# A change to a kernel

A Trainium2 kernel in raw Bass. Each change is traced through the code before it is run; then its result is given, and at the end why.

## The inputs

From the reference program:

~~~python
kernel_name = 'mk_adj_preln_d1_adj_r2_a1c786'
_drawn_inputs = setup_inputs
def setup_inputs(seed: int=0):
    np.random.seed(seed)
    _w = jnp.asarray
    def _rec_inputs():
        import jax
        import jax.numpy as jnp
        _gk = jax.random.key(seed)
        x = -0.0005207 + 1.001 * jax.random.normal(jax.random.fold_in(_gk, 1), (8, 1024, 64), jnp.float32)
        _a = jax.random.bernoulli(jax.random.fold_in(_gk, 2), 0.0078125, (8, 1024, 1024))
        adj = _a.astype(jnp.int32)
        return (x, adj)
    x, adj = _rec_inputs()
    def _L0_gnn_setup():
        import jax, jax.numpy as jnp
        import numpy as np
        B, M, D, H, NBT = (128, 128, 64, 8, 5)
        NEG_SLOPE = 0.2
        key = jax.random.key(seed)
        ks = jax.random.split(key, 10)
        s = 1.0 / np.sqrt(D)
        sp = 1.0 / np.sqrt(D * H)
        return {'atom_embeddings': jax.random.normal(ks[0], (B, M, D), dtype=jnp.float32), 'edges': jax.random.randint(ks[1], (B, M, M), 0, NBT, dtype=jnp.int32), 'Wq': jax.random.normal(ks[2], (D, D * H), dtype=jnp.float32) * s, 'bq': jnp.zeros((D * H,), dtype=jnp.float32), 'Wk': jax.random.normal(ks[3], (D, D * H), dtype=jnp.float32) * s, 'bk': jnp.zeros((D * H,), dtype=jnp.float32), 'Wv': jax.random.normal(ks[4], (D, D * H), dtype=jnp.float32) * s, 'bv': jnp.zeros((D * H,), dtype=jnp.float32), 'edge_bias': jax.random.normal(ks[5], (NBT, H), dtype=jnp.float32) * 0.1, 'Wp': jax.random.normal(ks[6], (D * H, D), dtype=jnp.float32) * sp, 'bp': jnp.zeros((D,), dtype=jnp.float32)}
    _L0_gnn_all = _L0_gnn_setup()
    _L0_gnn_in = {k: v for k, v in _L0_gnn_all.items() if k in ('Wq', 'bq', 'Wk', 'bk', 'Wv', 'bv', 'edge_bias', 'Wp', 'bp')}
    del _L0_gnn_all
    return {'x': x, 'adj': adj, 'L0_gnn_Wq': _L0_gnn_in['Wq'], 'L0_gnn_bq': _L0_gnn_in['bq'], 'L0_gnn_Wk': _L0_gnn_in['Wk'], 'L0_gnn_bk': _L0_gnn_in['bk'], 'L0_gnn_Wv': _L0_gnn_in['Wv'], 'L0_gnn_bv': _L0_gnn_in['bv'], 'L0_gnn_edge_bias': _L0_gnn_in['edge_bias'], 'L0_gnn_Wp': _L0_gnn_in['Wp'], 'L0_gnn_bp': _L0_gnn_in['bp']}
def setup_inputs(seed=0):
    import zlib
    import numpy as np
    out = dict(_drawn_inputs(seed))
    spreads = {'L0_gnn_bq': (0.0, 0.8),
     'L0_gnn_bk': (0.0, 0.8),
     'L0_gnn_bv': (0.0, 0.1),
     'L0_gnn_bp': (0.0, 0.1)}
    factors = {'L0_gnn_edge_bias': 6.929}
    for name, (base, spread) in spreads.items():
        noise = np.random.default_rng([zlib.crc32(name.encode()), seed]).standard_normal(out[name].shape)
        drawn = base * np.exp(spread * noise) if base else spread * noise
        out[name] = jnp.asarray(drawn.astype(out[name].dtype))
    for name, factor in factors.items():
        out[name] = (out[name] * factor).astype(out[name].dtype)
    return out
~~~

## The kernel

This version passes the check below. Parts that the changes do not touch are left out, as marked.

~~~python
from contextlib import ExitStack
import concourse.bass as bass
from concourse import mybir
ALU = mybir.AluOpType
ACT = mybir.ActivationFunctionType
AX_X = mybir.AxisListType.X
F32 = mybir.dt.float32
F32R = mybir.dt.float32r
BF16 = mybir.dt.bfloat16
I32 = mybir.dt.int32
P = 128
NEG = -(2.0 ** 100)
# ... lines 13 to 15 left out
def preln_graph_attention(nc, x, adj, Wq, bq, Wk, bk, Wv, bv, edge_bias, Wp, bp, out):
    B, M, D = x.shape
    H = edge_bias.shape[1]
    assert (D, H, M, B % 2) == (64, 8, 1024, 0)
    TILES = B * M // P
    TPG = M // P
    MT = TPG // 2
    BLK = MT * P
    PAIRS = H // 2
# ... lines 25 to 27 left out
    CAP = 32
    SLOTS = TPG * CAP
# ... lines 30 to 38 stand in the diff
    out_blocks = out.rearrange("b (k t p) d -> (b k) p t d", p=P, t=MT)
    adj_tiles = adj.rearrange("b (t p) n -> (b t) p n", p=P)
    with ExitStack() as ctx, ExitStack() as prep, ExitStack() as fast:
        def sb(name, shape, dt=F32, stack=ctx):
            return stack.enter_context(nc.sbuf_tensor(name, shape, dt))
        def sem(name):
            return ctx.enter_context(nc.semaphore(name))
        ident = sb("ident", [P, P])
        q_bias = sb("q_bias", [P, H])
        u_rep = sb("u_rep", [P, 2, H, GQ], F32R)
        head_const = sb("head_const", [P, H])
        out_const = sb("out_const", [P, D])
        kind_bias = sb("kind_bias", [P, 5, H])
# ... lines 52 to 56 left out
        stage = sb("stage", [P, 2, M], F32R, prep)
        x_sq = sb("x_sq", [P, 2, TPG, D], F32, prep)
# ... lines 59 to 65 stand in the diff
        vecs = sb("vecs", [P, B * D], F32, fast)
        mask_rows = sb("mask_rows", [P, 2, GPT, SLOTS], BF16, fast)
# ... lines 68 to 77 left out
        adj_bf = sb("adj_bf", [P, 2, M], BF16, fast)
        adj_t = sb("adj_t", [P, 2, TPG, P], F32R, fast)
# ... lines 80 to 89 stand in the diff
        groups = sb("groups", [P, GPT], BF16, fast)
        lower = sb("lower", [P, P], BF16, fast)
# ... lines 92 to 94 left out
        same_h = sb("same_h", [P, H], F32, fast)
# ... lines 96 to 109 left out
        den = sb("den", [P, H], F32, fast)
        den_inv = sb("den_inv", [P, H], F32, fast)
        alone = sb("alone", [P, 1], F32, fast)
# ... lines 113 to 121 left out
        vp_hi = sb("vp_hi", [P, H * D], F32R)
        vp_lo = sb("vp_lo", [P, H * D], F32R)
# ... lines 124 to 152 left out
        bank = [ctx.enter_context(nc.psum_tensor(f"bank{i}", [P, 1024 if i < 2 else 512], F32)) for i in range(6)]
# ... lines 154 to 156 left out
        misc = bank[5]
        halves4 = [score_banks[i // 2][:, 512 * (i % 2):512 * (i % 2) + 512] for i in range(4)]
        row_bank, turned_bank, t_bank, m_bank = halves4
        o_part, nat_bank, adj_bank, q_bank = turn_banks[0][:, 0:256], turn_banks[1], o_bank, misc
# ... lines 161 to 168 left out
        consts_ready = sem("consts_ready")
# ... lines 170 to 192 left out
        adj_ready = sem("adj_ready")
        a_turned = sem("a_turned")
        adj_copied = sem("adj_copied")
        cnt_done = sem("cnt_done")
        cnt_ready = sem("cnt_ready")
# ... lines 198 to 217 left out
        vec_done = sem("vec_done")
# ... lines 219 to 227 left out
        probs_ready = sem("probs_ready")
        nat_done = sem("nat_done")
# ... lines 230 to 235 stand in the diff
        den_inv_ready = sem("den_inv_ready")
        alone_ready = sem("alone_ready")
        vec_added = sem("vec_added")
        sum_steps = sem("sum_steps")
        summed = sem("summed")
# ... lines 241 to 254 left out
        def tile(b, s, lag):
            return every(b, s, lag, 4)
        def piece(b, s, lag, count, stride=1):
# ... lines 258 to 288 left out
        def later(count, least=1):
            return not isinstance(count, int) or count >= least
# ... lines 291 to 293 left out
        def dense_programs():
            UNITS = 2 * H * MT
            A, Y, TURN, SUM, EXP = 3, 4, 5, 5, 6
            PV, DEN_INV, O_COPY, ROWS, NORM, ADD = 15, 18, 22, 24, 25, 26
# ... lines 298 to 324 left out
            den_ready = sem("d_den_ready")
            pv_done = sem("d_pv_done")
            o_copied = sem("d_o_copied")
# ... lines 328 to 332 left out
            v_weights = sem("d_v_weights")
# ... lines 334 to 455 left out
            def dense_tensor(pe):
# ... lines 457 to 491 left out
                def project_v(b, i):
                    heads = slice(256 * (i % TPG // 4), 256 * (i % TPG // 4) + 256)
# ... lines 494 to 519 left out
                def weigh_v(b, p, s):
                    if s == 0:
                        pe.wait_ge(probs_ready, 16 * (2 * PAIRS * b + p) + 16)
                        if later(2 * PAIRS * b + p, 1):
                            pe.wait_ge(o_copied, 2 * PAIRS * b + p)
# ... lines 525 to 532 left out
                def step(b, k):
# ... lines 534 to 549 left out
                    if p is not None and runs(b, k - ROWS):
                        free_misc(b, k)
                        pe.wait_ge(o_copied, 2 * PAIRS * b + p + 1)
# ... lines 553 to 569 left out
            def dense_scalar(act):
                main_path_done(act)
                nc.scalar.activation(g_parts[0:D, :].rearrange("p (h d) -> p h d", h=H), g_hi[0:D, :, 0, :].bitcast(F32),
                                     ACT.Copy).then_inc(q_weights, 1)
# ... lines 574 to 581 stand in the diff
                    for a in range(2):
                        rows = slice(D * a, D * a + D)
                        nc.scalar.activation(qt[0:D, k // 8 % 2, a, :], misc[rows, :], ACT.Identity,
                                             bias=q_bias[rows, 2 * c + a:2 * c + a + 1]).then_inc(q_hi, 1)
                def copy_v(b, i):
# ... lines 587 to 590 left out
                    nc.scalar.activation(vproj[:, t:t + 2, c:c + 2, :],
                                         misc[:, :].rearrange("p (t c d) -> p t c d", t=2, c=2), ACT.Copy)\
# ... lines 593 to 603 left out
                def sum_exp(b, k):
                    u = UNITS * b + k
                    p, a, mt = k // 8, k // MT % 2, k % MT
                    if k % 8 == 0 and later(2 * PAIRS * b + p, 2):
                        act.wait_ge(den_ready, 2 * PAIRS * b + p - 1)
# ... lines 609 to 632 left out
                graphs()
            def dense_vector(dve):
# ... lines 635 to 643 stand in the diff
                    consts = head_const[:, :].unsqueeze(2).to_broadcast([P, H, MT])
                    for half in range(2):
                        dst = d_beta[:, bass.ds(UNITS * g + UNITS // 2 * half, UNITS // 2)]\
                            .rearrange("p (h t) -> p h t", h=H)
                        t = slice(MT * half, MT * half + MT)
                        nc.vector.tensor_tensor(dst, parts[:, 0, :, t], consts, ALU.add).then_inc(beta_parts, 1)
                        dve.wait_ge(beta_parts, 2 * g + half + 1)
                        nc.vector.tensor_tensor(dst, parts[:, 1, :, t], dst, ALU.add).then_inc(beta_ready, 1)
                def q_lo_part(b, k, a):
                    c = k // 8 % PAIRS
                    rows = slice(D * a, D * a + D)
# ... lines 655 to 658 left out
                def kind_biases(b, k, t):
# ... lines 660 to 663 left out
                    for i, kind in enumerate((2, 3, 4)):
                        if later(n + 2 * i, 1):
                            dve.wait_ge(kind_steps, n + 2 * i + 1 if i else n)
                        nc.vector.tensor_scalar(share, masks[:, t, :], float(kind), kind_bias[:, kind, head:head + 1],
                                                ALU.is_equal, ALU.mult).then_inc(kind_steps, 1)
                        dve.wait_ge(kind_steps, n + 2 * i + 2)
                        nc.vector.tensor_tensor(unit_bias, unit_bias, share, ALU.add).then_inc(kind_steps, 1)
                    dve.wait_ge(kind_steps, n + 7)
                def take_scores(b, k):
# ... lines 673 to 682 left out
                    nc.vector.tensor_tensor_reduce(d_w[:, k % 8, :], score_banks[k % 2][:, :],
                                                   d_w[:, k % 8, :], 0.25, LEAST,
                                                   ALU.add, ALU.max, d_wmax[:, k % 8:k % 8 + 1]).then_inc(scores_taken, 1)
                def step(b, k):
# ... lines 687 to 690 left out
                    if two:
# ... lines 692 to 694 left out
                        nc.vector.scalar_tensor_tensor(d_shift_neg[:, cols], d_wmax[:, cols], -5.0, beta_two,
                                                       ALU.mult, ALU.subtract).then_inc(neg_ready, 1)
                    if runs(b, k):
                        take_scores(b, k)
                    if two:
                        dve.wait_ge(neg_ready, n + 1)
                        nc.vector.scalar_tensor_tensor(d_shift[:, cols], d_wmax[:, cols], -1.0, d_shift_neg[:, cols],
                                                       ALU.mult, ALU.min).then_inc(shift_ready, 1)
                    if runs(b, k - Y):
                        i = (k - Y) % 8
                        dve.wait_ge(a_ready, UNITS * b + k - Y + 1)
# ... lines 706 to 725 left out
                    if p is not None and runs(b, k - DEN_INV):
# ... lines 727 to 729 left out
                        nc.vector.reciprocal(d_den_inv[:, :], d_den[:, p % 2].rearrange("p t a -> p (t a)"))\
                            .then_inc(den_ready, 1)
                    p = every(k, NORM, 8)
                    if p is not None and runs(b, k - NORM):
                        dve.wait_ge(o_rows, 2 * PAIRS * b + p + 1)
                        dve.wait_ge(den_ready, 2 * PAIRS * b + p + 1)
# ... lines 736 to 755 left out
        def _(sp):
# ... lines 757 to 759 left out
            def load_adj(b, t):
                if later(TPG * b + t, 2):
                    sp.wait_ge(adj_ready, TPG * b + t - 1)
# ... lines 763 to 767 left out
            def store_out(b, half):
                sp.wait_ge(summed, TPG * b + MT * half + MT)
                sp.dma_start(out_blocks[bass.ds(2 * b + half, 1)]
                             .rearrange("a p t d -> p (a t) d"), x_res[:, half]).then_inc(out_done[half], 16)
            def move_masks(b, t):
                par, before = t % 2, MT * b + t // 2
                whole = mask_store[par, 0:GPT * P * SLOTS].rearrange("(g q s) -> q g s", q=P, s=SLOTS)
                own = mask_store[par].rearrange("(g r s) -> r g s", r=P + GQ, s=SLOTS)[0:GQ]
                sp.wait_ge(mask_copied, 4 * (TPG * b + t) + 4)
                if later(before):
                    sp.wait_ge(mask_in[par], 16 * H * before)
                sp.dma_start(whole, mask_own[:, par].rearrange("p g t j -> p g (t j)")).then_inc(mask_stored[par], 16)
                if later(before):
                    sp.wait_ge(scores_taken, 8 * (TPG * b + t) - 8)
# ... lines 782 to 787 stand in the diff
            def load_natural(g, f):
                sp.dma_start(h_nl[:, 2 * f:2 * f + 2, :].bitcast(F32),
                             nl_store[bass.ds(TPG * g + 2 * f, 2)].rearrange("t p d -> p t d")).then_inc(nl_in[f], 16)
            def step(b, s):
                t = tile(b, s, LOAD)
                if t is not None and later(TPG * b + t, 2):
                    load_adj(b, t)
                g = every(b, s, LOAD, PPG)
                if g is not None and later(b + g):
                    if later(b + g, 2):
                        sp.wait_ge(q_lo_ready, 32 * (b + g) - 31)
                    load_stack(b + g)
# ... lines 800 to 805 stand in the diff
                    if last[1] == 0:
                        sp.wait_ge(col_sums, b + 1)
                    load_natural(b + 1, last[1])
                t = tile(b, s, OUT)
# ... lines 810 to 828 left out
            sp.dma_start(kind_bias[:, :, :].rearrange("p k h -> p (k h)"),
                         edge_bias.rearrange("(a k) h -> a (k h)", a=1).to_broadcast([P, 5 * H])).then_inc(kinds_landed, 16)
# ... lines 831 to 849 left out
        def _(pool):
            nc.gpsimd.memset(ident[:, :], 0.0).then_inc(ident_zero, 1)
            pool.wait_ge(ident_zero, 1)
            nc.gpsimd.affine_select(out=ident[:, :], in_=ident[:, :], compare_op=ALU.not_equal, fill=1.0, base=0,
# ... lines 854 to 858 left out
            nc.gpsimd.tensor_scalar(counts_to[:, :], counts_int[:, :], 1.0, 0.0, ALU.mult, ALU.add).then_inc(consts_ready, 1)
            nc.gpsimd.affine_select(out=lower[:, :], in_=lower[:, :], compare_op=ALU.is_ge, fill=0.0, base=0,
                                    pattern=[[1, P]], channel_multiplier=-1).then_inc(consts_ready, 1)
# ... lines 862 to 877 stand in the diff
            def add_heads(b, t):
                n, row = TPG * b + t, x_res[:, t // MT % 2, t % MT, :]
                pool.wait_ge(proj_taken, 2 * n + 2)
                pool.wait_ge(vec_added, n + 1)
                for i, heads in enumerate((4, 2, 1)):
                    if i:
                        pool.wait_ge(sum_steps, 3 * n + i)
                    nc.gpsimd.tensor_tensor(o_all[:, 0:heads, :], o_all[:, 0:heads, :], o_all[:, heads:2 * heads, :], ALU.add)\
                        .then_inc(sum_steps, 1)
                pool.wait_ge(sum_steps, 3 * n + 3)
                nc.gpsimd.tensor_tensor(row, row, o_all[:, 0, :], ALU.add).then_inc(summed, 1)
# ... lines 889 to 926 left out
        def _(pe):
# ... lines 928 to 932 left out
            pe.transpose(turn_banks[1][:, 256:268], vec_rows, ident[0:12, 0:12]).then_inc(w_turned, 1)
# ... lines 934 to 936 left out
            both = slice(0, D), slice(D, P)
            for a, rows in enumerate(both):
# ... lines 939 to 946 left out
                sums = (o_bank, misc)[a][:, 0:PAIRS]
# ... lines 948 to 954 left out
            def turn_graph(g):
                pe.wait_ge(nl_lo, g + 1)
                for j in range(2 * g, 2 * g + 2):
                    if j >= 2:
                        pe.wait_ge(stack_copied, j - 1)
                    for i in range(MT):
                        last = pe.transpose(halves4[j % 2][:, P * i:P * i + P],
                                            natural_of(g)[:, MT * (j % 2) + i, :].bitcast(F32), ident[:, :])
                    last.then_inc(nl_turned, 1)
            turn_graph(0)
# ... lines 965 to 976 stand in the diff
            def q_bank_uses(b, s):
                t = tile(b, s, RANK)
                if t is not None:
                    yield val_ready, TPG * b + t + 1
                due = beta_piece(b, s, BETA)
                if due is not None:
                    yield beta_picked, 2 * (b + due[0]) + due[1] + 1
                due = q_piece(b, s, QFILL)
                if due is not None:
                    yield q_lo_ready, 8 * (4 * b + due[0]) + 2 * due[1] + 2
# ... lines 987 to 992 left out
            def free(uses, b, s, i):
                past = list(uses(b, s))[:i]
                while not past and s > 0:
                    s -= 1
                    past = list(uses(b, s))
                if past:
                    pe.wait_ge(*past[-1])
# ... lines 1000 to 1056 left out
            def weigh(b, p):
# ... lines 1058 to 1060 left out
                if later(n):
                    pe.wait_ge(o_copied, n)
                for u in range(2):
                    for k in range(2):
                        last = pe.matmul(o_part[0:D + 1, P * u:P * u + P], nat_sb[:, t % 2, p % 4 * 2 + u, k, :],
                                         pt[:, p % 2, u, k, :], start=(k == 0), stop=(k == 1))
                last.then_inc(pv_done, 1)
            def turn_adj(b, t, s):
                pe.wait_ge(adj_ready, TPG * b + t + 1)
                free(adj_bank_uses, b, s, 0)
                for k in range(TPG):
                    last = pe.transpose(adj_bank[:, :].bitcast(BF16)[:, P * k:P * k + P], adj_bf[:, t % 2, P * k:P * k + P],
                                        ident_bf[:, :])
                last.then_inc(a_turned, 1)
            def count(b, t, s):
                free(adj_bank_uses, b, s, 0)
                for k in range(TPG):
                    last = pe.matmul(adj_bank[:, GPT * k:GPT * k + GPT], adj_bf[:, t % 2, P * k:P * k + P], groups[:, :],
                                     start=True, stop=True)
                last.then_inc(cnt_done, 1)
            def rank(b, t, s):
                pe.wait_ge(used_ready, TPG * b + t + 1)
                free(q_bank_uses, b, s, 0)
                pe.matmul(q_bank[:, 0:TPG * GPT], lower[:, :], used[:, t % 2, :], start=True, stop=True)\
# ... lines 1085 to 1095 stand in the diff
                if p is not None:
                    scores(b, p)
                p = pair(b, s, TURN)
                if p is not None:
                    turn_y(b, p)
                p = pair(b, s, PV)
# ... lines 1102 to 1107 left out
                if due is not None:
                    gather_masks(b, *due)
# ... lines 1110 to 1121 stand in the diff
                i = 0
                t = tile(b, s, RANK)
# ... lines 1124 to 1154 left out
                if g is not None:
                    free(q_bank_uses, b, s, i)
                    for k in range(TPG):
                        last = pe.matmul(misc[:, 0:2], h_nl[:, k, :], ones_r[:, :], start=(k == 0), stop=(k == TPG - 1))
                    last.then_inc(col_sums, 1)
                    i += 1
                g = every(b, s, VEC, PPG)
                if g is not None:
# ... lines 1163 to 1169 stand in the diff
                    pe.transpose(misc[0:1, 0:P], flag_col[:, :], ident[:, :]).then_inc(flag_turned, 1)
            for s in range(K0):
# ... lines 1172 to 1182 left out
        def _(act):
# ... lines 1184 to 1194 left out
            def high(g):
# ... lines 1196 to 1199 left out
                nc.scalar.activation(natural_of(g)[:, :, 0:D], rows_of(g), ACT.Copy).then_inc(nl_hi, 1)
# ... lines 1201 to 1210 left out
            for dst, src in ((wqT, turn_banks[0][:, 0:256]), (wkT, turn_banks[0][:, 256:512]),
                             (wvT, turn_banks[1][:, 0:256])):
                nc.scalar.activation(dst, src.rearrange("p (c d) -> p c d", d=D), ACT.Copy).then_inc(wT_ready, 1)
            nc.scalar.activation(temp[:, 2816:2828], turn_banks[1][:, 256:268], ACT.Copy).then_inc(wT_ready, 1)
            squares(1)
            high(0)
            roots(1)
# ... lines 1218 to 1224 stand in the diff
                for rows in both:
                    nc.scalar.activation(g_hi[rows].rearrange("p (c a) z d -> p a c z d", a=2)[:, a],
                                         first[0:D, 0:256].rearrange("p (c d) -> p c d", d=D)
                                         .unsqueeze(2).to_broadcast([D, PAIRS, 2, D]),
                                         ACT.Copy, scale=QSCALE).then_inc(hi_weights, 1)
# ... lines 1230 to 1236 stand in the diff
            def copy_adj(b, t):
                n = TPG * b + t
                act.wait_ge(a_turned, n + 1)
                if later(n, 2):
                    act.wait_ge(mask_filled, 4 * n - 4)
                nc.scalar.activation(adj_t[:, t % 2].rearrange("p t m -> p (t m)"), adj_bank[:, :].bitcast(BF16), ACT.Square,
# ... lines 1243 to 1251 left out
            def copy_keys(b, t, f):
# ... lines 1253 to 1256 left out
                nc.scalar.activation(t_sb[:, t % 2].rearrange("p g t j -> p t g j")[:, 2 * f:2 * f + 2],
                                     t_bank[:, :].rearrange("p (t g j) -> p t g j", t=2, g=GPT), ACT.Copy)\
# ... lines 1259 to 1265 left out
                                     ACT.Exp, scale=0.8).then_inc(probs_ready, 1)
            def copy_o(b, p):
# ... lines 1268 to 1275 stand in the diff
                n, t, i = PPG * b + p, p // 4, p % 4
                act.wait_ge(nat_done, n + 1)
                if later(n, 8):
                    act.wait_ge(pv_done, n - 7)
                nc.scalar.activation(nat_sb[:, t % 2, 2 * i:2 * i + 2, :, 0:D].rearrange("p u k d -> p (u k) d"),
                                     nat_bank[:, 0:256].rearrange("p (i d) -> p i d", d=D), ACT.Copy).then_inc(nat_copied, 1)
# ... lines 1282 to 1291 left out
            def step(b, s):
# ... lines 1293 to 1319 left out
                if g is not None:
                    act.wait_ge(vec_done, b + g + 1)
                    nc.scalar.activation(vecs[:, bass.ds(D * (b + g), D)], misc[:, 0:D], ACT.Copy).then_inc(vec_ready, 1)
# ... lines 1323 to 1343 left out
        def _(dve):
            def center(g):
# ... lines 1346 to 1348 left out
                nc.vector.scalar_tensor_tensor(rows_of(g), row_sum[:, tiles_of(g)].unsqueeze(2).to_broadcast([P, TPG, D]),
                                               -1.0 / D, rows_of(g), ALU.mult, ALU.add).then_inc(centered, 1)
            def variance(g):
                dve.wait_ge(squares_ready, g + 1)
                nc.vector.tensor_reduce(square_sum[:, tiles_of(g)], x_sq[:, g % 2], AX_X, ALU.add).then_inc(square_sums, 1)
# ... lines 1354 to 1356 left out
            def normed(g):
                dve.wait_ge(std_ready, g + 1)
                nc.vector.reciprocal(row_rstd[:, tiles_of(g)], row_std[:, tiles_of(g)]).then_inc(rstd_ready, 1)
                dve.wait_ge(rstd_ready, g + 1)
                nc.vector.scalar_tensor_tensor(rows_of(g), rows_of(g), 0.0,
                                               row_rstd[:, tiles_of(g)].unsqueeze(2).to_broadcast([P, TPG, D]),
                                               ALU.max, ALU.mult).then_inc(h_ready, 1)
            def low(g):
                part = natural_of(g)
# ... lines 1366 to 1393 left out
            both = slice(0, D), slice(D, P)
            for a in range(2):
                first, second = score_banks[a][:, 0:512], score_banks[a][:, 512:1024]
                for rows in both:
                    for z in range(2):
                        g_hi_part, g_lo_part = (part[rows].rearrange("p (c a) z d -> p a z c d", a=2)[:, a, z]
                                                for part in (g_hi, g_lo))
                        nc.vector.scalar_tensor_tensor(g_lo_part, first[0:D, 0:256].rearrange("p (c d) -> p c d", d=D),
                                                       QSCALE, g_hi_part.bitcast(F32), ALU.mult, ALU.subtract)
                    u_hi, u_lo = (u_rep[rows, k].rearrange("p (c a) q -> p a c q", a=2)[:, a] for k in range(2))
                    nc.vector.scalar_tensor_tensor(u_lo, first[0:D, 256:260].unsqueeze(2).to_broadcast([D, PAIRS, GQ]),
                                                   QSCALE, u_hi.bitcast(F32), ALU.mult, ALU.subtract).then_inc(folded, 1)
                nc.vector.tensor_scalar(q_bias[:, :].rearrange("p (c a) -> p a c", a=2)[:, a],
                                        second[:, 256:260], QSCALE, None, ALU.mult)
                nc.vector.tensor_copy(head_const[:, :].rearrange("p (c a) -> p a c", a=2)[:, a],
                                      (o_bank, misc)[a][:, 0:PAIRS]).then_inc(flag_steps, 1)
            nc.vector.tensor_copy(out_const[:, :], turn_banks[0][:, 0:D]).then_inc(folded, 2)
            dve.wait_ge(flag_steps, 3)
# ... lines 1412 to 1418 stand in the diff
                dve.nop(nofuse=True)
                nc.vector.tensor_tensor_reduce(cnt[:, t % 2, :], adj_bank[:, 0:TPG * GPT], zeros[:, :], 1.0, 0.0,
                                               ALU.add, ALU.add, cnt_sums[:, t % TPG:t % TPG + 1]).then_inc(cnt_ready, 1)
            def flag_used(b, t):
                n = TPG * b + t
                dve.wait_ge(cnt_ready, n + 1)
# ... lines 1425 to 1427 left out
            def take_ranks(b, t):
# ... lines 1429 to 1433 left out
                nc.vector.tensor_tensor_reduce(val[:, t % 2, :], q_bank[:, 0:TPG * GPT], used[:, t % 2, :], 1.0, 0.0,
                                               ALU.mult, ALU.max, val_max[:, t % TPG:t % TPG + 1]).then_inc(val_ready, 1)
            def low_q(b, y, c):
                for a in range(2):
                    head, n = 2 * c + a, 4 * b + y
                    dve.wait_ge(q_hi_ready, 8 * n + 2 * c + 2)
                    nc.vector.scalar_tensor_tensor(q_lo[:, y % 2, :, GQ * head:GQ * head + GQ],
# ... lines 1441 to 1443 left out
                                                   ALU.add, ALU.subtract).then_inc(q_lo_ready, 1)
            def pick_beta(b, g, half):
                n = b + g
                dve.wait_ge(beta_done, 2 * n + half + 1)
                nc.vector.scalar_tensor_tensor(beta_pick[:, half], misc[:, :].rearrange("p (g q) -> p g q", q=GQ),
                                               head_rows[:, :], same_q[:, :].unsqueeze(1).to_broadcast([P, CAP, GQ]),
                                               ALU.add, ALU.mult).then_inc(beta_picked, 1)
                dve.wait_ge(beta_picked, 2 * n + half + 1)
                nc.vector.tensor_reduce(beta[:, bass.ds(2 * PPG * b + 2 * PPG * g + CAP * half, CAP)],
                                        beta_pick[:, half], AX_X, ALU.add).then_inc(beta_ready, 1)
            def take_scores(b, p, u):
                n, t, i = PPG * b + p, p // 4, slot(p, u)
                if u == 0:
                    if p % 4 == 0:
                        dve.wait_ge(mask_in[t % 2], 16 * H * (MT * b + t // 2 + 1))
# ... lines 1459 to 1462 left out
                nc.vector.tensor_tensor_reduce(w[:, i, :], row_bank[:, SLOTS * u:SLOTS * u + SLOTS],
                                               mask_rows[:, t % 2, p % 4 * 2 + u, :], 0.25, LEAST_KEPT,
                                               ALU.add, ALU.max, wmax[:, i:i + 1]).then_inc(scores_taken, 1)
# ... lines 1466 to 1476 left out
            def step(b, s):
                p = pair(b, s, Y)
                if p is not None:
                    for u in range(2):
                        i = slot(p, u)
                        dve.wait_ge(a_ready, 2 * PPG * b + 2 * p + u + 1)
                        nc.vector.scalar_tensor_tensor(w[:, i, :], w[:, i, :], shift[:, i:i + 1], a_line[:, i % 2, :],
                                                       ALU.add, ALU.max).then_inc(y_ready, 1)
# ... lines 1485 to 1492 left out
                if t is not None:
                    flag_used(b, t)
                    if t % TPG == TPG - 1:
                        dve.wait_ge(adj_copied, TPG * b + t + 1)
                        cols = square_sums_adj[:, bass.ds(TPG * b + t - TPG + 1, TPG)]
                        nc.vector.tensor_tensor(cols, cols, cnt_sums[:, :], ALU.subtract).then_inc(kinds_noted, 1)
# ... lines 1499 to 1508 left out
                if four:
# ... lines 1510 to 1515 left out
                    nc.vector.scalar_tensor_tensor(shift_neg[:, cols], wmax[:, cols], -5.0, beta_four,
                                                   ALU.mult, ALU.subtract).then_inc(neg_ready, 1)
# ... lines 1518 to 1520 left out
                if four:
                    dve.wait_ge(neg_ready, n + 1)
                    nc.vector.scalar_tensor_tensor(shift[:, cols], wmax[:, cols], -1.0, shift_neg[:, cols],
                                                   ALU.mult, ALU.min).then_inc(shift_ready, 1)
# ... lines 1525 to 1530 left out
                if four:
                    dve.wait_ge(shift_ready, n + 1)
                    nc.vector.tensor_tensor(a_bias[:, cols], shift[:, cols], beta_four, ALU.add).then_inc(a_bias_ready, 1)
                if isinstance(b, int) and b == B - 1:
                    flags(s)
# ... lines 1536 to 1561 stand in the diff
                    dve.wait_ge(vals_noted, B)
                    nc.vector.tensor_scalar(val_top[:, :], val_top[:, :], -float(CAP), None, ALU.add).then_inc(flag_steps, 1)
                if s == K0 + 13:
                    dve.wait_ge(kinds_noted, B)
                    dve.wait_ge(flag_steps, 4)
                    nc.vector.tensor_reduce(flag_parts[:, 0:1], square_sums_adj[:, :], AX_X, ALU.max).then_inc(flag_steps, 1)
                    nc.vector.tensor_reduce(flag_parts[:, 1:2], val_top[:, :], AX_X, ALU.max).then_inc(flag_steps, 1)
                if s == K0 + 14:
                    dve.wait_ge(flag_steps, 6)
                    nc.vector.tensor_reduce(flag_col[:, :], flag_parts[:, 0:2], AX_X, ALU.max).then_inc(flag_steps, 1)
                if s == K0 + 17:
                    dve.wait_ge(flag_turned, 1)
                    nc.vector.tensor_reduce(flag_top[:, :], misc[0:1, 0:P], AX_X, ALU.max).then_inc(flag_steps, 1)
                    dve.wait_ge(flag_steps, 8)
                    nc.vector.tensor_scalar(other_kinds[:, :], flag_top[:, :], 0.0, None, ALU.is_gt).then_inc(kinds_known, 1)
            for s in range(K0):
# ... lines 1578 to 1588 left out
                if s == 2:
                    dve.wait_ge(kinds_landed, 16)
# ... lines 1591 to 1598 stand in the diff
            for b in range(B):
                for s in range(K0, K0 + PPG):
# ... lines 1601 to 1622 left out
~~~

## The check

Each version is built for the chip and then run in the instruction-level simulator with its race detector on. The run must end, and the outputs must be finite and agree with the reference within bounds. A version can fail by a data race, a semaphore race, a deadlock, NaN or inf, wrong values, a read of memory that it has not written, or a refusal by the build. The simulator fills memory that was never written with NaN and refuses most reads of bytes that still belong to an earlier tile.

## Change 1, to the kernel above

~~~diff
--- before.py
+++ after.py
@@ -30,9 +30,9 @@
     PPG = 4 * TPG
     RING = 8
     PARTS = ((0, 8), (8, 32), (32, 64))
-    LOAD, CONV, TURN_A, COUNT, USED, RANK, VAL, ONEHOT = 0, 4, 5, 6, 7, 8, 9, 9
+    LOAD, CONV, COUNT, TURN_A, USED, RANK, VAL, ONEHOT = 0, 4, 6, 7, 7, 8, 9, 9
     MASK, MASK_OUT, TFILL, QFILL, BETA, COLSUM, VEC = 10, 14, 13, 9, 6, 18, 22
-    SCORE, A_LINE, Y, TURN, PV, X_ADD, PROJ, NORM, SUM, OUT = 17, 19, 20, 21, 22, 24, 27, 28, 30, 31
+    SCORE, A_LINE, Y, TURN, PV, X_ADD, MOVE_O, PROJ, NORM, SUM, OUT = 17, 19, 20, 21, 22, 24, 26, 28, 29, 31, 32
     K0, SETTLED = 32, 24
     x_tiles = x.rearrange("b (t p) d -> p (b t) d", p=P)
     x_blocks = x.rearrange("b (k t p) d -> (b k) p t d", p=P, t=MT)
@@ -59,7 +59,7 @@
         temp = sb("temp", [P, 3712], F32, prep)
         prep.close()
         w = sb("w", [P, 2 * RING, SLOTS], F32, fast)
-        ot_sb = sb("ot_sb", [P, 2, H, P], F32, fast)
+        o_turned = sb("o_turned", [P, 2, H, P], F32, fast)
         pt = sb("pt", [P, 2, 2, 2, P], F32, fast)
         a_line = sb("a_line", [P, 2, SLOTS], F32, fast)
         o_all = sb("o_all", [P, H, D], F32, fast)
@@ -80,10 +80,12 @@
         onehot = sb("onehot", [P, 2, TPG, GPT, CAP], F32R, fast)
         x_res = sb("x_res", [P, 2, MT, D], F32, fast)
         mean_rep = sb("mean_rep", [P, P], F32, fast)
-        w_sum = sb("w_sum", [P, D], F32, fast)
+        w_sum = sb("w_sum", [P, 2, D], F32, fast)
         g_hi = sb("g_hi", [P, H, 2, D], F32R, fast)
         g_lo = sb("g_lo", [P, H, 2, D], F32R, fast)
-        w_ext = sb("w_ext", [P, H, D + 1], F32, fast)
+        w_pair = sb("w_pair", [P, PAIRS, P], F32, fast)
+        o_pairs = sb("o_pairs", [P, 2, PAIRS, P], F32, fast)
+        den_rows = sb("den_rows", [P, 2, P], F32, fast)
         both_halves = sb("both_halves", [P, D], F32R, fast)
         ones_r = sb("ones_r", [P, 2], F32R, fast)
         ident_bf = sb("ident_bf", [P, P], BF16, fast)
@@ -230,6 +232,7 @@
         nat_copied = sem("nat_copied")
         pv_done = sem("pv_done")
         o_copied = sem("o_copied")
+        o_moved = [sem(f"o_moved{i}") for i in range(2)]
         proj_done = sem("proj_done")
         proj_taken = sem("proj_taken")
         den_ready = sem("den_ready")
@@ -574,8 +577,10 @@
                 nc.scalar.activation(g_parts[D:P, :].rearrange("p (h d) -> p h d", h=H), g_lo[D:P, :, 0, :].bitcast(F32),
                                      ACT.Copy).then_inc(q_weights, 1)
                 for rows in (slice(0, D), slice(D, P)):
-                    nc.scalar.activation(vp_hi[rows, :].rearrange("p (h d) -> p h d", h=H), w_ext[0:D, :, 0:D],
-                                         ACT.Copy).then_inc(v_weights, 1)
+                    for a, heads in enumerate((slice(0, D), slice(D, P))):
+                        last = nc.scalar.activation(vp_hi[rows, :].rearrange("p (c a d) -> p a c d", a=2, d=D)[:, a],
+                                                    w_pair[heads, :, D * a:D * a + D], ACT.Copy)
+                    last.then_inc(v_weights, 1)
                 def q_hi_parts(b, k):
                     c = k // 8 % PAIRS
                     act.wait_ge(q_products, 2 * PAIRS * b + k // 8 + 1)
@@ -635,9 +640,11 @@
                 main_path_done(dve)
                 dve.wait_ge(v_weights, 2)
                 for rows in (slice(0, D), slice(D, P)):
-                    nc.vector.tensor_tensor(vp_lo[rows, :].rearrange("p (h d) -> p h d", h=H), w_ext[0:D, :, 0:D],
-                                            vp_hi[rows, :].rearrange("p (h d) -> p h d", h=H).bitcast(F32), ALU.subtract)\
-                        .then_inc(v_weights, 1)
+                    for a, heads in enumerate((slice(0, D), slice(D, P))):
+                        lo, hi = (part[at, :].rearrange("p (c a d) -> p a c d", a=2, d=D)[:, a]
+                                  for part, at in ((vp_lo, rows), (vp_hi, heads)))
+                        last = nc.vector.tensor_tensor(lo, w_pair[heads, :, D * a:D * a + D], hi.bitcast(F32), ALU.subtract)
+                    last.then_inc(v_weights, 1)
                 def add_beta(g):
                     parts = misc[:, 0:2 * H * TPG].rearrange("p (t i h) -> p i h t", i=2, h=H)
                     dve.wait_ge(beta_products, g + 1)
@@ -782,6 +789,15 @@
                 sp.wait_ge(mask_stored[par], 16 * before + 16)
                 for h in range(H):
                     sp.dma_start(mask_rows[GQ * h:GQ * h + GQ, par], own).then_inc(mask_in[par], 16)
+            def move_o(b, t):
+                n, par = TPG * b + t, t % 2
+                sp.wait_ge(o_copied, 4 * n + 4)
+                if later(n, 2):
+                    sp.wait_ge(proj_done, 2 * n - 2)
+                heads = o_turned[0:D, par].rearrange("p (c a) q -> p c a q", a=2)
+                for a, rows in enumerate((slice(0, D), slice(D, P))):
+                    sp.dma_start(o_pairs[rows, par], heads[:, :, a]).then_inc(o_moved[par], 16)
+                sp.dma_start(den_rows[0:H, par], o_turned[D:D + 1, par]).then_inc(o_moved[par], 16)
             def load_stack(g):
                 sp.dma_start(h_stack[:, bass.ds(M * (g % 2), M)].bitcast(F32),
                              stack_store[:, bass.ds(M * g, M)]).then_inc(stack_in, 16)
@@ -800,6 +816,9 @@
                 t = tile(b, s, MASK_OUT)
                 if t is not None:
                     move_masks(b, t)
+                t = tile(b, s, MOVE_O)
+                if t is not None:
+                    move_o(b, t)
                 last = piece(b, s, TFILL + 1, 4)
                 if last is not None and last[0] == TPG - 1 and not (isinstance(b, int) and b == B - 1):
                     sp.wait_ge(t_filled, 4 * TPG * b + 4 * TPG - 3 + last[1])
@@ -862,16 +881,15 @@
             nc.gpsimd.memset(zeros[:, :], 0.0).then_inc(consts_ready, 1)
             nc.gpsimd.memset(val_top[:, :], 0.0).then_inc(consts_ready, 1)
             nc.gpsimd.memset(mask_bias[:, :], NEG).then_inc(consts_ready, 1)
-            nc.gpsimd.memset(w_ext[:, :, :], 0.0).then_inc(consts_ready, 1)
+            nc.gpsimd.memset(w_pair[:, :, :], 0.0).then_inc(consts_ready, 1)
             nc.gpsimd.memset(nat_sb[:, :, :, :, D:D + 1], 1.0).then_inc(consts_ready, 1)
             pool.wait_ge(consts_ready, 7)
-            nc.gpsimd.memset(w_ext[D:D + 1, :, D:D + 1], 1.0).then_inc(consts_ready, 1)
-            pool.wait_ge(consts_ready, 8)
             def convert(b, t):
                 n = TPG * b + t
                 pool.wait_ge(adj_landed[t % 2], 16 * (MT * b + t // 2 + 1))
                 if later(n, 2):
                     pool.wait_ge(cnt_done, n - 1)
+                    pool.wait_ge(a_turned, n - 1)
                 pool.nop(nofuse=True)
                 nc.gpsimd.tensor_scalar(adj_bf[:, t % 2, :], adj_in[:, t % 2, :], 1.0, 0.0, ALU.mult, ALU.add)\
                     .then_inc(adj_ready, 1)
@@ -965,12 +983,12 @@
             pe.wait_ge(stack_copied, 2)
             pe.wait_ge(consts_done, 1)
             def adj_bank_uses(b, s):
+                t = tile(b, s, COUNT)
+                if t is not None:
+                    yield cnt_ready, TPG * b + t + 1
                 t = tile(b, s, TURN_A)
                 if t is not None:
                     yield adj_copied, TPG * b + t + 1
-                t = tile(b, s, COUNT)
-                if t is not None:
-                    yield cnt_ready, TPG * b + t + 1
                 due = piece(b, s, PROJ, 2)
                 if due is not None:
                     yield proj_taken, 2 * (TPG * b + due[0]) + due[1] + 1
@@ -1085,11 +1103,14 @@
                     .then_inc(rank_done, 1)
             def project(b, t, e, s):
                 n = TPG * b + t
-                pe.wait_ge(o_copied, 4 * n + 4)
-                free(adj_bank_uses, b, s, len(list(adj_bank_uses(b, s))) - 1)
-                for h in range(4):
-                    last = pe.matmul(adj_bank[:, (D + 1) * h:(D + 1) * h + D + 1], ot_sb[0:D + 1, t % 2, 4 * e + h, :],
-                                     w_ext[0:D + 1, 4 * e + h, :], start=True, stop=True)
+                pe.wait_ge(o_moved[t % 2], 48 * (n // 2) + 48)
+                free(adj_bank_uses, b, s, 0)
+                for c in range(2):
+                    last = pe.matmul(adj_bank[:, P * c:P * c + P], o_pairs[:, t % 2, 2 * e + c, :], w_pair[:, 2 * e + c, :],
+                                     start=True, stop=True)
+                if e == 0:
+                    last = pe.matmul(adj_bank[:, 2 * P:2 * P + H], den_rows[0:H, t % 2, :], ident[0:H, 0:H],
+                                     start=True, stop=True)
                 last.then_inc(proj_done, 1)
             def step(b, s):
                 p = pair(b, s, SCORE)
@@ -1110,12 +1131,12 @@
                 p = pair(b, s, SCORE)
                 if p is not None:
                     natural(b, p)
+                t = tile(b, s, COUNT)
+                if t is not None:
+                    count(b, t, s)
                 t = tile(b, s, TURN_A)
                 if t is not None:
                     turn_adj(b, t, s)
-                t = tile(b, s, COUNT)
-                if t is not None:
-                    count(b, t, s)
                 due = piece(b, s, PROJ, 2)
                 if due is not None:
                     project(b, *due, s)
@@ -1163,7 +1184,9 @@
                     free(q_bank_uses, b, s, i)
                     pe.wait_ge(mean_ready, b + g + 1)
                     pe.wait_ge(w_sum_ready, 1)
-                    pe.matmul(misc[:, 0:D], mean_rep[:, :], w_sum[:, :], start=True, stop=True).then_inc(vec_done, 1)
+                    for a in range(2):
+                        last = pe.matmul(misc[:, 0:D], mean_rep[:, :], w_sum[:, a, :], start=(a == 0), stop=(a == 1))
+                    last.then_inc(vec_done, 1)
                 if isinstance(b, int) and b == B - 1 and s == K0 + 16:
                     free(q_bank_uses, b, s, i)
                     pe.wait_ge(flag_steps, 7)
@@ -1218,7 +1241,7 @@
             squares(2)
             high(1)
             act.wait_ge(fold_ready, 1)
-            act.wait_ge(consts_ready, 8)
+            act.wait_ge(consts_ready, 7)
             both = slice(0, D), slice(D, P)
             for a in range(2):
                 first, second = score_banks[a][:, 0:512], score_banks[a][:, 512:1024]
@@ -1230,7 +1253,7 @@
                     nc.scalar.activation(u_rep[rows, 0].rearrange("p (c a) q -> p a c q", a=2)[:, a],
                                          first[0:D, 256:260].unsqueeze(2).to_broadcast([D, PAIRS, GQ]),
                                          ACT.Copy, scale=QSCALE).then_inc(hi_weights, 1)
-                nc.scalar.activation(w_ext[0:D].rearrange("p (c a) d -> p a c d", a=2)[:, a, :, 0:D],
+                nc.scalar.activation(w_pair[both[a], :, D * a:D * a + D],
                                      second[0:D, 0:256].rearrange("p (c d) -> p c d", d=D), ACT.Copy)\
                     .then_inc(hi_weights, 1)
             copy_turned(0)
@@ -1268,8 +1291,8 @@
                 n, t, i = PPG * b + p, p // 4, p % 4
                 act.wait_ge(pv_done, n + 1)
                 if i == 0 and later(TPG * b + t, 2):
-                    act.wait_ge(proj_done, 2 * (TPG * b + t) - 2)
-                nc.scalar.activation(ot_sb[0:D + 1, t % 2, :, 32 * i:32 * i + 32].rearrange("p h (u q) -> p u h q", u=2),
+                    act.wait_ge(o_moved[t % 2], 48 * ((TPG * b + t) // 2))
+                nc.scalar.activation(o_turned[0:D + 1, t % 2, :, 32 * i:32 * i + 32].rearrange("p h (u q) -> p u h q", u=2),
                                      o_part[0:D + 1, :].rearrange("p (u h q) -> p u h q", u=2, h=H), ACT.Copy)\
                     .then_inc(o_copied, 1)
             def copy_natural(b, p):
@@ -1412,7 +1435,7 @@
             nc.vector.tensor_tensor(same_h[:, :], same_h[:, :], head_const[:, :], ALU.mult).then_inc(heads_ready, 1)
             dve.wait_ge(heads_ready, 1)
             nc.vector.tensor_reduce(head_rows[:, :], same_h[:, :], AX_X, ALU.add).then_inc(consts_done, 1)
-            dve.wait_ge(consts_ready, 8)
+            dve.wait_ge(consts_ready, 7)
             def take_counts(b, t):
                 n = TPG * b + t
                 dve.wait_ge(cnt_done, n + 1)
@@ -1536,26 +1559,25 @@
             def norm(b, t, e):
                 n, heads = TPG * b + t, slice(4 * e, 4 * e + 4)
                 dve.wait_ge(proj_done, 2 * n + e + 1)
-                if e == 0 and later(n):
-                    dve.wait_ge(summed, n)
-                parts = adj_bank[:, 0:4 * (D + 1)].rearrange("p (h d) -> p h d", d=D + 1)
-                nc.vector.tensor_scalar(den[:, heads], parts[:, :, D], 1e-30, None, ALU.max).then_inc(den_ready, 1)
+                parts = adj_bank[:, 0:2 * P].rearrange("p (h d) -> p h d", d=D)
                 if e == 0:
-                    nc.vector.tensor_scalar(alone[:, :], parts[:, 0, D:D + 1], 0.5, None, ALU.is_lt).then_inc(alone_ready, 1)
-                dve.wait_ge(den_ready, 2 * n + e + 1)
-                nc.vector.reciprocal(den_inv[:, heads], den[:, heads]).then_inc(den_inv_ready, 1)
-                if e == 0:
+                    sums = adj_bank[:, 2 * P:2 * P + H]
+                    nc.vector.tensor_scalar(den[:, :], sums, 1e-30, None, ALU.max).then_inc(den_ready, 1)
+                    nc.vector.tensor_scalar(alone[:, :], sums[:, 0:1], 0.5, None, ALU.is_lt).then_inc(alone_ready, 1)
+                    dve.wait_ge(den_ready, n + 1)
+                    nc.vector.reciprocal(den_inv[:, :], den[:, :]).then_inc(den_inv_ready, 1)
                     dve.wait_ge(alone_ready, n + 1)
                     if t % TPG == 0:
                         dve.wait_ge(vec_ready, b + t // TPG + 1)
                     if t % MT == 0:
                         dve.wait_ge(x_added, 2 * b + t // MT + 1)
+                    if later(n):
+                        dve.wait_ge(summed, n)
                     nc.vector.scalar_tensor_tensor(x_res[:, t // MT % 2, t % MT, :], vecs[:, bass.ds(D * b + D * (t // TPG), D)], alone[:, :],
                                                    x_res[:, t // MT % 2, t % MT, :], ALU.mult, ALU.add)\
                         .then_inc(vec_added, 1)
-                dve.wait_ge(den_inv_ready, 2 * n + e + 1)
-                nc.vector.tensor_tensor(o_all[:, heads, :], parts[:, :, 0:D],
-                                        den_inv[:, heads].unsqueeze(2).to_broadcast([P, 4, D]), ALU.mult)\
+                    dve.wait_ge(den_inv_ready, n + 1)
+                nc.vector.tensor_tensor(o_all[:, heads, :], parts, den_inv[:, heads].unsqueeze(2).to_broadcast([P, 4, D]), ALU.mult)\
                     .then_inc(proj_taken, 1)
             def flags(s):
                 if s == K0 + 12:
@@ -1591,8 +1613,10 @@
                     for kind in range(2, 5):
                         nc.vector.tensor_tensor(kind_bias[:, kind, :], kind_bias[:, kind, :], kind_bias[:, 1, :], ALU.subtract)
                 if s == 18:
-                    for rows in both:
-                        last = nc.vector.tensor_reduce(w_sum[rows, :], w_ext[0:D, :, 0:D].rearrange("p h d -> p d h"), AX_X, ALU.add)
+                    for a, heads in enumerate(both):
+                        for rows in both:
+                            last = nc.vector.tensor_reduce(w_sum[rows, a, :], w_pair[heads, :, D * a:D * a + D]
+                                                           .rearrange("p c d -> p d c"), AX_X, ALU.add)
                     last.then_inc(w_sum_ready, 1)
                 if s == NORM - 1:
                     settle(dve)
~~~

### Trace

1. Hunks in order.
- Lags: COUNT becomes 6 and TURN_A 7 (TURN_A was 5, COUNT 6). MOVE_O 26 is new; PROJ is 28, NORM 29, SUM 31, OUT 32.
- `ot_sb` is renamed `o_turned`.
- `w_sum` becomes [P,2,D]. `w_ext` gives way to `w_pair` [P,4,128], plus `o_pairs` [P,2,4,128] and `den_rows` [P,2,128].
- Semaphores `o_moved[0..1]` are added.
- Dense scalar and vector: `vp_hi` and `vp_lo` are built from `w_pair`.
- SP: `move_o` with three DMAs, called in `step`.
- Pool: memset of `w_pair`; the eighth `consts_ready` goes; `convert` also waits on `a_turned`.
- PE: order of `adj_bank_uses`; `project`; order of count and turn in `step`; the vec matmul in two parts.
- ACT: `consts_ready` 7, copy into `w_pair`, wait of `copy_o` on `o_moved`.
- DVE: `consts_ready` 7, `norm`, `w_sum`.

2. Space. `w_ext` took 8·65·4 = 2080 bytes and `w_pair` takes 2048. `o_pairs` adds 4096, `den_rows` 1024 and `w_sum` 256. The growth is 5344 bytes per partition. Allocations are left out, so no total can be formed.

3. Use of `adj_bank` by step modulo 4. COUNT is at 6+4t (2), TURN_A at 7+4t (3), PROJ at 28+4t and 29+4t (0 and 1). Each step has one use, so `free(adj_bank_uses, b, s, 0)` yields the wait of the previous step's use. In the middle, turn at s=35 waits on `cnt_ready` of the count at s=34, and project e=0 at s=36 waits on `adj_copied`. Project e=1 at s=37 waits on `proj_taken` of e=0. Count at s=38 waits on `proj_taken` of e=1. The bank's hand-over is closed.

4. Are the inputs of these PE uses also ordered, now that count comes before turn? `convert` writes `adj_bf[:, t % 2, :]` on Pool with `.then_inc(adj_ready, 1)`. The PE side of that pair is in `turn_adj`: `pe.wait_ge(adj_ready, TPG * b + t + 1)`. `count` is printed whole: `free(adj_bank_uses, b, s, 0)`, then eight matmuls with stationary operand `adj_bf[:, t % 2, P * k:P * k + P]`, then `cnt_done`. It has no wait on `adj_ready`. With the old lags, turn at 5+4t had passed that wait one step before count at 6+4t. The new lags reverse this.

5. First trip, t=0. Count runs at s=6. `free` walks from s=5 down to s=0. COUNT, TURN_A and PROJ have no use at any of these steps, so `past` is empty and no wait is issued. The printed waits before the loop are on `nl_lo`, `stack_copied` and `consts_done`. `consts_done` comes from DVE's `head_rows` work and says nothing of `convert(0, 0)`. So PE can read `adj_bf[:, 0]` before or while Pool writes it.

6. Second trip and a middle one. For t=1, count is at s=10 and the last adj_bank use is turn of t=0 at s=7. Its bank wait is `adj_copied` ≥ 1, and the last `adj_ready` wait on PE was for 1, while the data needs 2. For n=8, turn of n=7 waited for 8 and count needs 9; its bank wait `proj_taken` concerns tile 2 (s=38 is preceded by project e=1 at s=37, t=2). `add_heads` lies on Pool, but that `proj_taken` comes from DVE's `norm`, whose `summed` wait reaches tile 1 only. That Pool work stands at lag 31, so for tile 1 at s=35, before `convert` of n=8 at s=36. That `summed` wait does not supply 9.

7. Could an omitted line order it? Some lines of PE's `step` are left out. The uses printed around there wait on `used_ready`, `val_ready`, `nl_lo` and `pv_done` partners. `used_ready` for tile n follows `cnt_ready` n+1, hence count itself, so it cannot precede count. No printed line supplies an `adj_ready` wait before count.

8. The write-after-read side: `convert` for n≥2 waits on `cnt_done` n-1 and `a_turned` n-1, which cover tile n-2's count and turn. This direction closes.

9. `move_o`. It waits on `o_copied` 4n+4 and for n≥2 on `proj_done` 2n-2, both halves of tile n-2, so `o_pairs` and `den_rows` are free. Three DMAs add 48 to `o_moved[par]`. For n=5, PE waits for 48·2+48=144, and tiles 1, 3 and 5 give 144. Tile 7's DMAs need `proj_done` 12, after PE has passed that wait, so increments do not mix across tiles. The Trainium skill's DMA page warns that a partial count of a shared semaphore proves nothing; only full totals are awaited here. `copy_o` of tile 7 waits for 144 before overwriting `o_turned[1]`, and tile 7's DMAs need `o_copied` after it. No cycle is seen: SP at 26+4t waits on copies fed by PV steps up to 25+4t.

10. Values of `project`. `o_pairs[64a+d, par, c, q]` is head 2c+a. `w_pair[64a.., c, 64a..]` holds that head's weights and zeros elsewhere, from the memset that ACT awaits with `consts_ready` 7. The product is [q, (a d)] per c, so head order is kept. `den_rows` [8,128] against `ident[0:8, 0:8]` gives [q, h] in columns 256 to 263, inside one bank of 512. The source of that DMA is [1,8,128] and its destination [8,128]: 1024 elements each, and the DMA page reckons with sides whose dims differ, so it is not clearly a refusal.

11. `norm`. At e=0 DVE writes `den` for all eight heads, waits for n+1, then inverts; e=1 reuses `den_inv` after the e=0 wait on n+1. `summed` n precedes both the `x_res` update and the `o_all` write. PE's e=1 write waits on `proj_taken` 2n+1, after the reads of `sums`. Closed.

12. `w_sum` sums each half's heads and duplicates them over both row halves; two accumulating matmuls add the two. `vp_lo` takes both inputs at `heads`, and `vp_hi` has equal halves, guarded by `v_weights` 2. Closed.

13. Weighing. The moved output and block-diagonal weights hold together. The one open access is count's read of `adj_bf`, unordered against Pool's write of the same tile at t=0 and at t=1. Late data there could also mean stale contents, but the missing order exists on every schedule, so, unless PE reads `adj_bf` before Pool has written it at all (then a read of memory not yet written), the race detector is expected to report it first.

Verdict before the run: it fails with a data race (chance of passing: 5 in 100).

### Result

The version failed with a data race.

~~~text
RaceCondition: Single-core race (core 0)
READ(adj_bf) without proper synchronization with prior op WRITE(adj_bf) which is Pool instruction #18, but this READ is only synchronized with Pool instructions through #17.
Prior Instruction I-1721 :  PL TensorScalarPtr out=[dt.bfloat16@adj_bf_set:[[2048, 128], [1, 1024]]] in=[dt.int32@adj_in_set:[[2048, 128], [1, 1024]], 1, 0] op0=AluOpType.mult reverse0=False op1=AluOpType.add reverse1=False apply_transpose=False is_tensor_scalar_addr=False is_scalar_tensor_tensor=False is_tensor_tensor_scan=False negate_second_output=False  update:S[adj_ready]++1
Current Instruction I-5766 :  PE Matmult out=[dt.float32@bank4_set:[[512, 128], [1, 8]]] in=[dt.bfloat16@groups_set:[[8, 128], [1, 8]], dt.bfloat16@adj_bf_set:[[2048, 128], [1, 128]]] start_tensor_calc=True stop_tensor_calc=True tile_size=(128, 128) tile_position=(0, 0) 
~~~

## Trying a fix

Steps 4 and 5 found this fault. The message names the `adj_bf` WRITE, Pool instruction #18 with `update:S[adj_ready]++1`, and a PE Matmult READ with `groups`, which is `count`, synchronized only through #17. `count` must wait for its own tile's `adj_ready`; `turn_adj` waits too late.

~~~diff
--- before.py
+++ after.py
@@ -1092,4 +1092,5 @@
                 last.then_inc(a_turned, 1)
             def count(b, t, s):
+                pe.wait_ge(adj_ready, TPG * b + t + 1)
                 free(adj_bank_uses, b, s, 0)
                 for k in range(TPG):
~~~

`count` then follows `convert` of its tile, and the later turn follows in PE order. Lag 4 on Pool precedes lag 6 on PE, and `convert` needs only tile n-2's count and turn, so the wait closes no cycle. The risk is a hidden second fault: `count` now waits on the `proj_taken` of the same step, and the order of `take_counts` and `norm` in DVE's step is left out. A deadlock there is possible but less likely. Chance of passing: 86 in 100.

The patched version passed the check.

The pass confirms that a wait on `adj_ready` in `count` is enough for the check, and that no second fault stops it; the patched version was not run on a chip. The patch cures the race and gives up no part of the change. The wait kept in `turn_adj` is now redundant and adds no order. "`convert` needs only tile n-2's count and turn" is false: it also has `pool.wait_ge(adj_landed[t % 2], ...)`. The deadlock risk rested on left-out lines of DVE's step.

## Why change 1 failed

The rule, from the message: a PE read must be synchronised with the Pool instruction that wrote the bytes. For tile 0 in this code only `adj_ready` does that. `free(adj_bank_uses, b, s, 0)` guards the bank and not `adj_bf`.

Before the change, `TURN_A` 5 and `COUNT` 6 let the turn's wait cover the count one step later.

A chip could be harmed (not run): the Trainium skill's overview page says that engines run in parallel and that unsynchronised access to the same memory is a real hazard, so counts could come from old or partly written bytes.

The trace in hindsight. The verdict before the run was right, by the true cause. Step 4 decided it: `count` printed whole without `adj_ready`, and the lags reversed. Step 5 showed that tile 0 has no bank wait either. Recounted and agreeing: 5344 bytes, steps 34 to 38, 144 for `o_moved`, and columns 256 to 263. Step 2 formed no total because allocations are left out, and step 7 rested in part on left-out lines of `step`. The patched version differs from the failing one only by the added wait, so its pass settles for the check the space and the [1,8,128] to [8,128] DMA of step 10. It also supports steps 9 to 12 there.

To carry over. When a change swaps the order of two readers of one buffer on a queue, check which of them carries the producer's wait; a wait for the output bank does not by itself order the input. Put the input wait in the reader that now comes first, or anywhere before it on that queue, unless another chain of waits already orders it after the producer.
